# Gated decayed linear attention over 32 heads, then top-2 expert feed-forward

A Trainium2 kernel in raw Bass, and a series of changes to it. Each change is traced through the code, then its result is given.

Each of the five engines runs its own instruction stream, and explicit semaphores carry every cross-engine order. Phase g projects head g into q, k and gate while head g - 1 is attended in eight 128-token chunks; phases 0 to 3 are unrolled, the following ones run in a loop of two phases per trip, and the last head is attended after it. The scalar engine rounds operands to float32r high parts, vector or gpsimd subtracts to get the low parts, and the tensor engine forms each product of split operands from three matmuls. After the heads, `out_tile` finishes the output projection, gpsimd adds the scaled `yacc` to the residual in `xs`, the vector engine adds the last two heads' scaled projection in `x2`, and tiles are normalised in groups of two and transposed. Eight experts then run over the tiles through the four rotating banks of `ps_out`, weighted by a top-2 route computed from the turned logits.

## The inputs

The reference program's inputs, by name, type and shape:

~~~text
L0_attn_hidden_states: float32 [1, 1024, 512]
L0_attn_qkv_w: float32 [12288, 512]
L0_attn_out_w: float32 [512, 4096]
L0_attn_gate_w: float32 [4096, 512]
L0_attn_norm_w: float32 [4096]
L0_ffn_W_gate: float32 [512, 8]
L0_ffn_b_gate: float32 [8]
L0_ffn_W_e: float32 [8, 512, 512]
L0_ffn_b_e: float32 [8, 512]
~~~

## The kernel

This version passes the check below.

~~~python
from contextlib import ExitStack
import numpy as np
import concourse.bass as bass
from concourse import mybir
from concourse.alu_op_type import AluOpType as ALU
F32 = mybir.dt.float32
F32R = mybir.dt.float32r
ACT = mybir.ActivationFunctionType
AX_X = mybir.AxisListType.X
P = 128
TOKENS, HID = 1024, 512
HEADS, HD = 32, 128
EXPERTS, TOP_K = 8, 2
EPS = 1e-5
TILES = TOKENS // P
HC = HID // P
HALF = TOKENS // 2
WCOLS = 3 * HD + 2 * HD
V0 = 3 * HD
BANKS = 6
ORDER = [("q", 0), ("k", 0), ("q", 1), ("k", 1), ("g", 0), ("g", 1)]
COL = {"q": 0, "k": HD, "g": 2 * HD}
PIECES = BANKS * HC // TILES
MASK, QD, KD, BD, NW = 0, HD, 2 * HD, 2 * HD + 1, 2 * HD + 2
CCOLS = 2 * HD + 3
KVN = TILES - 1
LAST = HEADS + 2
FIRST = 4
class Phase:
    def __init__(self, base, reg=None):
        self.base, self.reg, self.half = base, reg, base % 2
    def times(self, n, plus=0):
        c = n * self.base + plus
        return c if self.reg is None else self.reg * (2 * n) + c
    def pair(self, n, plus=0):
        c = n * (self.base // 2) + plus
        return c if self.reg is None else self.reg * n + c
    def flags(self):
        if self.reg is not None:
            return True, True, self.half == 1, True
        g = self.base
        return 1 <= g <= HEADS, g < HEADS, self.half == 1 and 3 <= g < HEADS, g >= 2
def need(eng, semaphore, value):
    if not isinstance(value, int) or value > 0:
        eng.wait_ge(semaphore, value)
def layer(nc, x, weights, experts, head_consts, w_gate, b_gate, b_exp, tri, out):
    with ExitStack() as ctx:
        def sb(name, shape, dt=F32):
            return ctx.enter_context(nc.sbuf_tensor(name, shape, dt))
        def psum(name):
            return ctx.enter_context(nc.psum_tensor(name, [P, 512], F32))
        def sem(name):
            return ctx.enter_context(nc.semaphore(name))
        xs = sb("xs", [P, TILES, HID])
        yacc = sb("yacc", [P, TILES, HID])
        xh = sb("xh", [P, HC, TOKENS], F32R)
        xl = sb("xl", [P, HC, TOKENS], F32R)
        raw = [sb(f"raw{j}", [P, HC, WCOLS]) for j in range(2)]
        wh = [sb(f"wh{j}", [P, HC, WCOLS], F32R) for j in range(2)]
        wl = [sb(f"wl{j}", [P, HC, WCOLS], F32R) for j in range(2)]
        qT = [sb(f"qT{j}", [P, TOKENS]) for j in range(2)]
        kT = [sb(f"kT{j}", [P, TOKENS]) for j in range(2)]
        gT = [sb(f"gT{j}", [P, TOKENS]) for j in range(2)]
        qdT = [sb(f"qdT{j}", [P, TOKENS]) for j in range(2)]
        v = sb("v", [P, TILES, 2 * HD])
        cst = [sb(f"cst{j}", [P, CCOLS]) for j in range(2)]
        kn = sb("kn", [P, HD])
        pm = sb("pm", [P, P])
        kv = [sb(f"kv{j}", [P, HD]) for j in range(2)]
        sq = [sb(f"sq{j}", [P, HALF]) for j in range(2)]
        gt = [sb(f"gt{j}", [P, HALF]) for j in range(2)]
        gh = [sb(f"gh{j}", [P, TOKENS], F32R) for j in range(2)]
        gl = [sb(f"gl{j}", [P, TOKENS], F32R) for j in range(2)]
        sqacc = sb("sqacc", [P, TOKENS])
        ident = sb("ident", [P, P])
        ones = sb("ones", [P, 2])
        stats = sb("stats", [P, TILES, 6])
        mv = sb("mv", [P, TILES, 2])
        var = sb("var", [P, TILES])
        root = sb("root", [P, TILES])
        inv = sb("inv", [P, TILES])
        tmp = sb("tmp", [P, TILES])
        rstd = sb("rstd", [P, TILES])
        rs = sb("rs", [P, TILES])
        negm = sb("negm", [P, TILES])
        wgh = sb("wgh", [P, HC, P], F32R)
        wgl = sb("wgl", [P, HC, P], F32R)
        bg = sb("bg", [EXPERTS, 1])
        tri_sb = sb("tri_sb", [P, EXPERTS, EXPERTS])
        lg = sb("lg", [P, TILES // 2, EXPERTS])
        more = sb("more", [P, TILES // 2, EXPERTS, EXPERTS])
        same = sb("same", [P, TILES // 2, EXPERTS, EXPERTS])
        rank = sb("rank", [P, TILES, EXPERTS])
        route = sb("route", [P, EXPERTS, TILES])
        bias = [v[:, 2 * j:2 * j + 2, :].rearrange("p a b -> p (a b)") for j in range(2)]
        z, relu = gt, sq
        wg = qT[0][:, 0:HC * P].rearrange("p (c n) -> p c n", c=HC)
        lgT = qT[1][0:EXPERTS, :]
        ps_proj = [psum(f"ps_proj{j}") for j in range(2)]
        ps_vo = psum("ps_vo")
        ps_t = psum("ps_t")
        ps_s = psum("ps_s")
        ps_kv = psum("ps_kv")
        ps_o = [psum(f"ps_o{j}") for j in range(2)]
        ps_out = [ps_vo, ps_proj[0], ps_proj[1], ps_kv]
        x_in = [sem(f"x_in{t}") for t in range(TILES)]
        raw_in = [sem(f"raw_in{j}") for j in range(2)]
        cst_in = [sem(f"cst_in{j}") for j in range(2)]
        small_in = sem("small_in")
        bias_in = [sem(f"bias_in{j}") for j in range(2)]
        out_sent = sem("out_sent")
        ident_made = sem("ident_made")
        zeroed = sem("zeroed")
        yacc_zeroed = sem("yacc_zeroed")
        var_ready = sem("var_ready")
        root_ready = sem("root_ready")
        xn_ready = sem("xn_ready")
        xt_done = sem("xt_done")
        xh_ready = sem("xh_ready")
        xl_ready = sem("xl_ready")
        w_hi = [sem(f"w_hi{j}") for j in range(2)]
        w_lo = [sem(f"w_lo{j}") for j in range(2)]
        wg_hi = sem("wg_hi")
        wg_lo = sem("wg_lo")
        proj_done = sem("proj_done")
        proj_ready = sem("proj_ready")
        qd_ready = sem("qd_ready")
        v_done = sem("v_done")
        v_ready = sem("v_ready")
        t_done = sem("t_done")
        kn_ready = sem("kn_ready")
        s_done = sem("s_done")
        pm_ready = sem("pm_ready")
        kv_done = sem("kv_done")
        kv_ready = sem("kv_ready")
        o_done = sem("o_done")
        sq_ready = sem("sq_ready")
        sq_added = sem("sq_added")
        gt_ready = sem("gt_ready")
        gh_ready = sem("gh_ready")
        gl_ready = sem("gl_ready")
        y_done = sem("y_done")
        y_added = sem("y_added")
        y_scaled = sem("y_scaled")
        y_based = sem("y_based")
        x2_ready = sem("x2_ready")
        norm_ready = sem("norm_ready")
        rs_ready = sem("rs_ready")
        logit_ready = sem("logit_ready")
        logit_turned = sem("logit_turned")
        rms_done = sem("rms_done")
        logit_done = sem("logit_done")
        routed = sem("routed")
        f_done = sem("f_done")
        z_ready = sem("z_ready")
        relu_ready = sem("relu_ready")
        f_added = sem("f_added")
        step = sem("step")
        block = ctx.enter_context(nc.Block())
        G1 = TILES // 2
        G2 = 2
        GROUPS = TILES // G2
        SCALED = 3
        SPLITS = HC * (LAST // 2)
        def expert_splits(e):
            return SPLITS + HC * (e // 2 + e % 2)
        def loop(engine):
            return nc.Fori(0, (HEADS - FIRST) // 2, engines=[engine], hint_back_edge=True)
        @block.sync
        def _(sp):
            for t in range(G1):
                sp.dma_start(xs[:, t, :], x[t * P:(t + 1) * P, :]).then_inc(x_in[t], 16)
            sp.dma_start(raw[0][:, :, :], weights[0]).then_inc(raw_in[0], 16)
            for t in range(G1, TILES):
                sp.dma_start(xs[:, t, :], x[t * P:(t + 1) * P, :]).then_inc(x_in[t], 16)
            sp.dma_start(raw[1][:, :, :], weights[1]).then_inc(raw_in[1], 16)
            sp.dma_start(bg[:, :], b_gate).then_inc(small_in, 16)
            sp.dma_start(tri_sb[:, :, :], tri).then_inc(small_in, 16)
            def phase(g):
                attend, project, goes_out, before = g.flags()
                j = g.half
                if project:
                    if before:
                        need(sp, gl_ready, g.times(2, -2))
                    sp.dma_start(cst[j][:, :], head_consts[g.times(1)]).then_inc(cst_in[j], 16)
                    need(sp, w_lo[j], g.pair(HC, HC))
                    sp.dma_start(raw[j][:, :, :], weights[g.times(1, 2)]).then_inc(raw_in[j], 16)
            for g in range(FIRST):
                phase(Phase(g))
            with loop(mybir.EngineType.SP) as r:
                phase(Phase(FIRST, r))
                phase(Phase(FIRST + 1, r))
            sp.wait_ge(o_done, 2 * (HEADS - 1))
            sp.dma_start(wg, w_gate).then_inc(small_in, 16)
            sp.wait_ge(o_done, 2 * HEADS)
            sp.dma_start(bias[0], b_exp[0].broadcast_to([P, HID])).then_inc(bias_in[0], 16)
            sp.wait_ge(w_lo[1], SPLITS)
            sp.dma_start(raw[1][:, :, 0:HID], experts[1]).then_inc(raw_in[1], 16)
            for e in range(EXPERTS):
                if e + 1 < EXPERTS:
                    need(sp, z_ready, TILES * e)
                    sp.dma_start(bias[(e + 1) % 2], b_exp[e + 1].broadcast_to([P, HID])).then_inc(bias_in[(e + 1) % 2], 16)
                if e + 2 < EXPERTS:
                    sp.wait_ge(w_lo[e % 2], expert_splits(e))
                    sp.dma_start(raw[e % 2][:, :, 0:HID], experts[e + 2]).then_inc(raw_in[e % 2], 16)
            for t in range(TILES):
                sp.wait_ge(f_added, TILES * (EXPERTS - 1) + t + 1)
                sp.dma_start(out[t * P:(t + 1) * P, :], xs[:, t, :]).then_inc(out_sent, 16)
            sp.wait_ge(out_sent, 16 * TILES)
        @block.gpsimd
        def _(pool):
            nc.gpsimd.memset(ident[:, :], 0.0).then_inc(ident_made, 1)
            pool.wait_ge(ident_made, 1)
            nc.gpsimd.affine_select(out=ident[:, :], in_=ident[:, :], compare_op=ALU.not_equal, fill=1.0,
                                    base=0, pattern=[[-1, P]], channel_multiplier=1).then_inc(ident_made, 1)
            nc.gpsimd.memset(ones[:, :], 1.0).then_inc(zeroed, 1)
            nc.gpsimd.memset(sqacc[:, :], 0.0).then_inc(zeroed, 1)
            for c in range(HC):
                pool.wait_ge(w_hi[0], c + 1)
                nc.gpsimd.tensor_tensor(wl[0][:, c, :], raw[0][:, c, :], wh[0][:, c, :].bitcast(F32),
                                        ALU.subtract).then_inc(w_lo[0], 1)
            pool.wait_ge(zeroed, 2)
            pool.wait_ge(xt_done, TILES)
            nc.gpsimd.memset(yacc[:, :, :], 0.0).then_inc(yacc_zeroed, 1)
            def add_squares(g, head, k):
                pool.wait_ge(sq_ready, g.times(2, 2 * head + k + 1))
                need(pool, sq_added, g.times(2, 2 * head + k))
                cols = slice(k * HALF, (k + 1) * HALF)
                nc.gpsimd.tensor_tensor(sqacc[:, cols], sqacc[:, cols], sq[k][:, :], ALU.add).then_inc(sq_added, 1)
            def phase(g):
                attend, project, goes_out, before = g.flags()
                j = g.half
                if before:
                    add_squares(g, -2, 1)
                if project:
                    pool.wait_ge(cst_in[j], g.pair(16, 16))
                    for k in range(2):
                        pool.wait_ge(proj_ready, g.times(BANKS, 2 * k + 1))
                        cols = slice(k * HALF, (k + 1) * HALF)
                        nc.gpsimd.tensor_tensor(
                            qdT[j][:, cols].rearrange("p (c i) -> p c i", i=P),
                            qT[j][:, cols].rearrange("p (c i) -> p c i", i=P),
                            cst[j][:, QD:QD + P].unsqueeze(1).broadcast_to([P, HALF // P, P]),
                            ALU.mult).then_inc(qd_ready, 1)
                if attend:
                    add_squares(g, -1, 0)
            for g in range(FIRST):
                phase(Phase(g))
            with loop(mybir.EngineType.Pool) as r:
                phase(Phase(FIRST, r))
                phase(Phase(FIRST + 1, r))
            for g in (HEADS, HEADS + 1):
                phase(Phase(g))
            for t in range(TILES):
                if t < SCALED:
                    pool.wait_ge(y_scaled, t + 1)
                else:
                    pool.wait_ge(rs_ready, 1)
                    nc.gpsimd.tensor_scalar(yacc[:, t, :], yacc[:, t, :], rs[:, t:t + 1], None,
                                            ALU.mult).then_inc(y_scaled, 1)
                    pool.wait_ge(y_scaled, t + 1)
                nc.gpsimd.tensor_tensor(xs[:, t, :], xs[:, t, :], yacc[:, t, :], ALU.add).then_inc(y_based, 1)
            for n in range(EXPERTS * TILES):
                t = n % TILES
                pool.wait_ge(relu_ready, n + 1)
                if n >= TILES:
                    pool.wait_ge(f_added, n - TILES + 1)
                else:
                    pool.wait_ge(xn_ready, TILES + t + 1)
                nc.gpsimd.tensor_tensor(xs[:, t, :], xs[:, t, :], relu[n % 2][:, :], ALU.add).then_inc(f_added, 1)
        @block.scalar
        def _(act):
            def roots(cols, count):
                act.wait_ge(var_ready, count)
                nc.scalar.activation(root[:, cols], var[:, cols], ACT.Sqrt).then_inc(root_ready, 1)
            def x_hi(n):
                t = n % TILES
                act.wait_ge(xt_done, n + 1)
                nc.scalar.activation(xh[:, :, t * P:(t + 1) * P],
                                     ps_o[n % 2][:, :].rearrange("p (c i) -> p c i", i=P),
                                     ACT.Copy).then_inc(xh_ready, 1)
            def w_hi_chunk(j, c, cols=WCOLS):
                nc.scalar.activation(wh[j][:, c, 0:cols], raw[j][:, c, 0:cols], ACT.Copy).then_inc(w_hi[j], 1)
            def phase(g):
                attend, project, goes_out, before = g.flags()
                j = g.half
                prev = 1 - j
                def squares(head, k):
                    act.wait_ge(o_done, g.times(2, 2 * head + k + 1))
                    need(act, sq_added, g.times(2, 2 * head + k - 1))
                    nc.scalar.activation(sq[k][:, :], ps_o[k][:, :], ACT.Square).then_inc(sq_ready, 1)
                def gated_hi(head, k):
                    m = (j + head) % 2
                    act.wait_ge(gt_ready, g.times(2, 2 * head + k + 1))
                    nc.scalar.activation(gh[m][:, k * HALF:(k + 1) * HALF], gt[k][:, :], ACT.Copy,
                                         scale=cst[m][:, NW:NW + 1]).then_inc(gh_ready, 1)
                for s in range(TILES):
                    if attend:
                        if s == 0:
                            act.wait_ge(cst_in[prev], g.pair(16, 16 * j))
                        act.wait_ge(t_done, g.times(TILES, s + 1 - TILES))
                        nc.scalar.activation(kn[:, :], ps_t[:, 0:HD], ACT.Copy,
                                             scale=cst[prev][:, KD:KD + 1]).then_inc(kn_ready, 1)
                    if project and j == 0 and s >= 1:
                        act.wait_ge(v_done, g.pair(TILES, s))
                        nc.scalar.activation(v[:, s - 1, :], ps_vo[:, 0:2 * HD], ACT.Silu).then_inc(v_ready, 1)
                    if g.reg is None and g.base == 0 and s == 2:
                        for t in range(G1, TILES):
                            x_hi(t)
                    if before and s == 0:
                        squares(-2, 1)
                    if before and s == 1:
                        if j == 0:
                            need(act, y_done, g.pair(TILES, -TILES))
                        gated_hi(-2, 1)
                    if attend and s == 4:
                        squares(-1, 0)
                    if attend and s == 5:
                        if goes_out:
                            act.wait_ge(y_done, g.pair(TILES, 4 - TILES))
                        gated_hi(-1, 0)
                    if project:
                        for b, (what, th) in enumerate(ORDER):
                            if (HC * b + HC - 1) // PIECES != s:
                                continue
                            act.wait_ge(proj_done, g.times(BANKS, b + 1))
                            if what == "g" and before:
                                act.wait_ge(gt_ready, g.times(2, -2))
                            dst = {"q": qT, "k": kT, "g": gT}[what][j][:, th * HALF:(th + 1) * HALF]
                            src = ps_proj[b % 2][:, :]
                            if what == "g":
                                nc.scalar.activation(dst, src, ACT.Tanh, scale=0.5).then_inc(proj_ready, 1)
                            else:
                                nc.scalar.activation(dst, src, ACT.Silu).then_inc(proj_ready, 1)
                    if s % 2 == 0 and g.times(1) is not None and (g.reg is not None or g.base + 1 < LAST):
                        if s == 0:
                            act.wait_ge(raw_in[prev], g.pair(16, 16 + 16 * j))
                            if j == 1:
                                act.wait_ge(v_done, g.pair(TILES, TILES))
                            elif before:
                                act.wait_ge(proj_done, g.times(BANKS))
                                need(act, y_done, g.pair(TILES, -TILES))
                        w_hi_chunk(prev, s // 2)
                if project and j == 0:
                    act.wait_ge(v_done, g.pair(TILES, TILES))
                    nc.scalar.activation(v[:, TILES - 1, :], ps_vo[:, 0:2 * HD], ACT.Silu).then_inc(v_ready, 1)
            roots(slice(0, G1), 1)
            act.wait_ge(raw_in[0], 16)
            for c in range(HC):
                w_hi_chunk(0, c)
                x_hi(c)
            roots(slice(G1, TILES), 2)
            for g in range(FIRST):
                phase(Phase(g))
            with loop(mybir.EngineType.Activation) as r:
                phase(Phase(FIRST, r))
                phase(Phase(FIRST + 1, r))
            for g in (HEADS, HEADS + 1):
                phase(Phase(g))
            roots(slice(0, TILES), 3)
            act.wait_ge(small_in, 3 * 16)
            nc.scalar.activation(wgh[:, :, :], wg, ACT.Copy).then_inc(wg_hi, 1)
            act.wait_ge(rs_ready, 1)
            def scale_y(t):
                nc.scalar.activation(yacc[:, t, :], yacc[:, t, :], ACT.Copy,
                                     scale=rs[:, t:t + 1]).then_inc(y_scaled, 1)
            def x2_norm(m):
                roots(slice(m * G2, (m + 1) * G2), 4 + m)
                act.wait_ge(norm_ready, m + 1)
                for t in range(m * G2, (m + 1) * G2):
                    nc.scalar.activation(yacc[:, t, :], xs[:, t, :], ACT.Identity, bias=negm[:, t:t + 1],
                                         scale=rstd[:, t:t + 1]).then_inc(xn_ready, 1)
            def logits(k):
                act.wait_ge(logit_done, k + 1)
                nc.scalar.activation(lgT[:, k * HALF:(k + 1) * HALF], ps_s[0:EXPERTS, :], ACT.Identity,
                                     bias=bg[:, :]).then_inc(logit_ready, 1)
            def weigh(e, t):
                n = TILES * e + t
                if e == 0 and t % (TILES // 2) == 0:
                    act.wait_ge(routed, 2 * t // TILES + 1)
                act.wait_ge(z_ready, n + 1)
                if n >= 2:
                    act.wait_ge(f_added, n - 1)
                nc.scalar.activation(relu[n % 2][:, :], z[n % 2][:, :], ACT.Relu,
                                     scale=route[:, e, t:t + 1]).then_inc(relu_ready, 1)
            def w_hi_expert(e, c):
                j = e % 2
                if c == 0:
                    act.wait_ge(raw_in[j], 16 * (LAST // 2 + e // 2 + e % 2))
                    if e >= 2:
                        act.wait_ge(f_done, TILES * (e - 1))
                    else:
                        act.wait_ge(y_done, TILES * HEADS // 2)
                w_hi_chunk(j, c, HID)
            for t in range(SCALED):
                scale_y(t)
            for m in range(GROUPS):
                x2_norm(m)
                for t in range(m * G2, (m + 1) * G2):
                    x_hi(TILES + t)
            logits(0)
            for t in range(TILES):
                if t in (1, 2, 3, 5):
                    w_hi_expert(1, {1: 0, 2: 1, 3: 2, 5: 3}[t])
                if t == TILES // 2:
                    logits(1)
                weigh(0, t)
            for e in range(1, EXPERTS):
                for t in range(TILES):
                    if t % 2 == 0 and e + 1 < EXPERTS:
                        w_hi_expert(e + 1, t // 2)
                    weigh(e, t)
        @block.vector
        def _(dve):
            links = [0]
            def link(ins):
                links[0] += 1
                ins.then_inc(step, 1)
                dve.wait_ge(step, links[0])
            def inverse_root(cols, count, dst):
                dve.wait_ge(root_ready, count)
                link(nc.vector.reciprocal(inv[:, cols], root[:, cols]))
                link(nc.vector.tensor_tensor(tmp[:, cols], inv[:, cols], inv[:, cols], ALU.mult))
                link(nc.vector.tensor_tensor(tmp[:, cols], tmp[:, cols], var[:, cols], ALU.mult))
                link(nc.vector.tensor_scalar(tmp[:, cols], tmp[:, cols], -0.5, 1.5, ALU.mult, ALU.add))
                link(nc.vector.tensor_tensor(dst[:, cols], inv[:, cols], tmp[:, cols], ALU.mult))
            def norm_stats(t):
                link(nc.vector.bn_stats(stats[:, t, :], xs[:, t, :]))
                link(nc.vector.bn_aggr(mv[:, t, :], stats[:, t, :]))
            def variances(cols):
                nc.vector.tensor_scalar(var[:, cols], mv[:, cols, 1], EPS, None, ALU.add).then_inc(var_ready, 1)
            def normalise(cols, count):
                inverse_root(cols, count, rstd)
                for t in range(cols.start, cols.stop):
                    nc.vector.tensor_scalar(yacc[:, t, :], xs[:, t, :], mv[:, t, 0:1], rstd[:, t:t + 1],
                                            ALU.subtract, ALU.mult).then_inc(xn_ready, 1)
            def x_lo(n):
                t = n % TILES
                dve.wait_ge(xh_ready, n + 1)
                cols = slice(t * P, (t + 1) * P)
                nc.vector.tensor_tensor(xl[:, :, cols], ps_o[n % 2][:, :].rearrange("p (c i) -> p c i", i=P),
                                        xh[:, :, cols].bitcast(F32), ALU.subtract).then_inc(xl_ready, 1)
            def w_lo_chunk(j, c, count, cols=WCOLS):
                dve.wait_ge(w_hi[j], count)
                nc.vector.tensor_tensor(wl[j][:, c, 0:cols], raw[j][:, c, 0:cols],
                                        wh[j][:, c, 0:cols].bitcast(F32), ALU.subtract).then_inc(w_lo[j], 1)
            def phase(g):
                attend, project, goes_out, before = g.flags()
                j = g.half
                prev = 1 - j
                def gated(head, k):
                    m = (j + head) % 2
                    dve.wait_ge(sq_ready, g.times(2, 2 * head + k + 1))
                    dve.wait_ge(proj_ready, g.times(BANKS, BANKS * head + 5 + k))
                    nc.vector.scalar_tensor_tensor(gt[k][:, :], gT[m][:, k * HALF:(k + 1) * HALF], 1.0,
                                                   ps_o[k][:, :], ALU.add, ALU.mult).then_inc(gt_ready, 1)
                def gated_lo(head, k):
                    m = (j + head) % 2
                    cols = slice(k * HALF, (k + 1) * HALF)
                    dve.wait_ge(gh_ready, g.times(2, 2 * head + k + 1))
                    nc.vector.scalar_tensor_tensor(gl[m][:, cols], gt[k][:, :], cst[m][:, NW:NW + 1],
                                                   gh[m][:, cols].bitcast(F32),
                                                   ALU.mult, ALU.subtract).then_inc(gl_ready, 1)
                def add_y(t):
                    if g.reg is None and g.base == 3 and t == 0:
                        dve.wait_ge(yacc_zeroed, 1)
                    dve.wait_ge(y_done, g.pair(TILES, t + 1 - TILES))
                    nc.vector.tensor_tensor(yacc[:, t, :], yacc[:, t, :], ps_vo[:, :], ALU.add).then_inc(y_added, 1)
                for s in range(TILES):
                    if attend:
                        if s == 0:
                            dve.wait_ge(cst_in[prev], g.pair(16, 16 * j))
                        dve.wait_ge(s_done, g.times(TILES, s + 1 - TILES))
                        nc.vector.tensor_tensor(pm[:, :], ps_s[:, 0:P], cst[prev][:, MASK:MASK + P],
                                                ALU.mult).then_inc(pm_ready, 1)
                    if goes_out and s >= 1:
                        add_y(s - 1)
                    if before and s == 0:
                        gated(-2, 1)
                    if attend and s == 4:
                        gated(-1, 0)
                    if before and s == 1:
                        gated_lo(-2, 1)
                    if attend and s == 5:
                        gated_lo(-1, 0)
                    if attend and s < KVN:
                        dve.wait_ge(kv_done, g.times(KVN, s + 1 - KVN))
                        if s == 0:
                            nc.vector.tensor_copy(kv[1][:, :], ps_kv[:, 0:HD]).then_inc(kv_ready, 1)
                        else:
                            dve.wait_ge(kv_ready, g.times(KVN, s - KVN))
                            nc.vector.scalar_tensor_tensor(kv[(s + 1) % 2][:, :], kv[s % 2][:, :],
                                                           cst[prev][:, BD:BD + 1], ps_kv[:, 0:HD],
                                                           ALU.mult, ALU.add).then_inc(kv_ready, 1)
                    if s % 2 == 1 and (g.reg is not None or g.base + 1 < LAST):
                        c = s // 2
                        w_lo_chunk(prev, c, g.pair(HC, c + 1 + HC * j))
                if goes_out:
                    add_y(TILES - 1)
            first, second = slice(0, G1), slice(G1, TILES)
            for t in range(G1):
                dve.wait_ge(x_in[t], 16)
                norm_stats(t)
            variances(first)
            normalise(first, 1)
            for t in range(G1):
                dve.wait_ge(x_in[G1 + t], 16)
                norm_stats(G1 + t)
                x_lo(t)
            variances(second)
            normalise(second, 2)
            for t in range(G1, TILES):
                x_lo(t)
            for g in range(FIRST):
                phase(Phase(g))
            with loop(mybir.EngineType.DVE) as r:
                phase(Phase(FIRST, r))
                phase(Phase(FIRST + 1, r))
            for g in (HEADS, HEADS + 1):
                phase(Phase(g))
            dve.wait_ge(rms_done, 1)
            nc.vector.tensor_scalar(var[:, :], ps_t[:, 0:2 * TILES:2], 1.0 / (HEADS * HD), EPS,
                                    ALU.mult, ALU.add).then_inc(var_ready, 1)
            inverse_root(slice(0, TILES), 3, rs)
            nc.vector.tensor_scalar(rs[:, :], rs[:, :], 0.5, None, ALU.mult).then_inc(rs_ready, 1)
            dve.wait_ge(rs_ready, 1)
            dve.wait_ge(wg_hi, 1)
            nc.vector.tensor_tensor(wgl[:, :, :], wg, wgh[:, :, :].bitcast(F32), ALU.subtract).then_inc(wg_lo, 1)
            def x2(t):
                dve.wait_ge(y_done, TILES * (HEADS // 2 - 1) + t + 1)
                dve.wait_ge(y_based, t + 1)
                nc.vector.scalar_tensor_tensor(xs[:, t, :], ps_out[t % 4][:, :], rs[:, t:t + 1], xs[:, t, :],
                                               ALU.mult, ALU.add).then_inc(x2_ready, 1)
                dve.wait_ge(x2_ready, t + 1)
            def choose(k):
                n = TILES // 2
                grid = [P, n, EXPERTS, EXPERTS]
                dve.wait_ge(logit_turned, k + 1)
                link(nc.vector.tensor_copy(lg[:, :, :].rearrange("p t e -> p (t e)"), ps_t[:, 0:n * EXPERTS]))
                other = lg[:, :, :].unsqueeze(2).broadcast_to(grid)
                own = lg[:, :, :].unsqueeze(3).broadcast_to(grid)
                link(nc.vector.tensor_tensor(more[:, :, :, :], other, own, ALU.is_gt))
                link(nc.vector.tensor_tensor(same[:, :, :, :], other, own, ALU.is_equal))
                link(nc.vector.tensor_tensor(same[:, :, :, :], same[:, :, :, :],
                                             tri_sb[:, :, :].unsqueeze(1).broadcast_to(grid), ALU.mult))
                link(nc.vector.tensor_tensor(more[:, :, :, :], more[:, :, :, :], same[:, :, :, :], ALU.add))
                link(nc.vector.tensor_reduce(rank[:, k * n:(k + 1) * n, :], more[:, :, :, :], AX_X, ALU.add))
                nc.vector.tensor_scalar(route[:, :, k * n:(k + 1) * n].rearrange("p e t -> p t e"),
                                        rank[:, k * n:(k + 1) * n, :], TOP_K - 0.5, 1.0 / TOP_K,
                                        ALU.is_lt, ALU.mult).then_inc(routed, 1)
            def add_bias(e, t):
                n = TILES * e + t
                if t == 0:
                    dve.wait_ge(bias_in[e % 2], 16 * (e // 2 + 1))
                dve.wait_ge(f_done, n + 1)
                if n >= 2:
                    dve.wait_ge(relu_ready, n - 1)
                nc.vector.tensor_tensor(z[n % 2][:, :], ps_out[n % 4][:, :], bias[e % 2],
                                        ALU.add).then_inc(z_ready, 1)
            def w_lo_expert(e, c):
                w_lo_chunk(e % 2, c, expert_splits(e) - HC + c + 1, HID)
            for m in range(GROUPS):
                cols = slice(m * G2, (m + 1) * G2)
                for t in range(cols.start, cols.stop):
                    x2(t)
                    norm_stats(t)
                variances(cols)
                if m >= 1:
                    for t in range(cols.start - G2, cols.start):
                        x_lo(TILES + t)
                inverse_root(cols, 4 + m, rstd)
                nc.vector.scalar_tensor_tensor(negm[:, cols], mv[:, cols, 0], -1.0, rstd[:, cols],
                                               ALU.mult, ALU.mult).then_inc(norm_ready, 1)
            for t in range(TILES - G2, TILES):
                x_lo(TILES + t)
            add_bias(0, 0)
            add_bias(0, 1)
            choose(0)
            for t in range(2, 5):
                add_bias(0, t)
                w_lo_expert(1, t - 2)
            choose(1)
            w_lo_expert(1, HC - 1)
            for t in range(5, TILES):
                add_bias(0, t)
            for e in range(1, EXPERTS):
                for t in range(TILES):
                    if t % 2 == 1 and e + 1 < EXPERTS:
                        w_lo_expert(e + 1, t // 2)
                    add_bias(e, t)
        @block.tensor
        def _(pe):
            def three(ps, stat, mov, first, last):
                nc.tensor.matmul(ps, stat[0], mov[1], start=first, stop=False)
                nc.tensor.matmul(ps, stat[0], mov[0], start=False, stop=False)
                return nc.tensor.matmul(ps, stat[1], mov[0], start=False, stop=last)
            def transpose_x(n):
                t = n % TILES
                pe.wait_ge(xn_ready, n + 1)
                if n >= 2:
                    pe.wait_ge(xl_ready, n - 1)
                for c in range(HC):
                    last = nc.tensor.transpose(ps_o[n % 2][:, c * P:(c + 1) * P],
                                               yacc[:, t, c * P:(c + 1) * P], ident[:, :])
                last.then_inc(xt_done, 1)
            def phase(g):
                attend, project, goes_out, before = g.flags()
                j = g.half
                prev = 1 - j
                for s in range(TILES):
                    tile = slice(s * P, (s + 1) * P)
                    if g.reg is None and g.base == 0 and s == 2:
                        for t in range(G1, TILES):
                            transpose_x(t)
                    if attend:
                        if s % 4 == 0:
                            pe.wait_ge(proj_ready, g.times(BANKS, s // 2 + 2 - BANKS))
                        need(pe, kn_ready, g.times(TILES, s - TILES))
                        nc.tensor.transpose(ps_t[:, 0:HD], kT[prev][:, tile], ident[:, :]).then_inc(t_done, 1)
                        need(pe, pm_ready, g.times(TILES, s - TILES))
                        nc.tensor.matmul(ps_s[:, 0:P], kT[prev][:, tile], qT[prev][:, tile],
                                         start=True, stop=True).then_inc(s_done, 1)
                    if project:
                        for n in range(PIECES * s, PIECES * (s + 1)):
                            b, c = n // HC, n % HC
                            what, th = ORDER[b]
                            if g.reg is None and g.base == 0 and c == 0 and b in (0, 2):
                                pe.wait_ge(xl_ready, G1 if b == 0 else TILES)
                            if b == 0:
                                pe.wait_ge(w_lo[j], g.pair(HC, c + 1))
                            if c == 0:
                                need(pe, proj_ready, g.times(BANKS, b - 1))
                            w = slice(COL[what], COL[what] + HD)
                            x0 = slice(th * HALF, (th + 1) * HALF)
                            last = three(ps_proj[b % 2][:, :], (wh[j][:, c, w], wl[j][:, c, w]),
                                         (xh[:, c, x0], xl[:, c, x0]), c == 0, c == HC - 1)
                            if c == HC - 1:
                                last.then_inc(proj_done, 1)
                    if attend:
                        vs = v[:, s, prev * HD:(prev + 1) * HD]
                        if s < KVN:
                            pe.wait_ge(kn_ready, g.times(TILES, s + 1 - TILES))
                            need(pe, kv_ready, g.times(KVN, s - KVN))
                            if s == 1 and j == 1:
                                pe.wait_ge(v_ready, g.pair(TILES, TILES))
                            nc.tensor.matmul(ps_kv[:, 0:HD], kn[:, :], vs, start=True, stop=True).then_inc(kv_done, 1)
                        o = ps_o[s // 4][:, (s % 4) * P:(s % 4 + 1) * P]
                        if s % 4 == 0:
                            need(pe, gt_ready, g.times(2, s // 4 - 3))
                        pe.wait_ge(pm_ready, g.times(TILES, s + 1 - TILES))
                        last = nc.tensor.matmul(o, vs, pm[:, :], start=True, stop=s == 0)
                        if s:
                            pe.wait_ge(kv_ready, g.times(KVN, s - KVN))
                            if s in (1, 4):
                                pe.wait_ge(qd_ready, g.times(2, s // 4 - 1))
                            last = nc.tensor.matmul(o, kv[s % 2][:, :], qdT[prev][:, tile], start=False, stop=True)
                        if s % 4 == 3:
                            last.then_inc(o_done, 1)
                    if project and j == 0:
                        if s == 0:
                            pe.wait_ge(w_lo[0], g.pair(HC, HC))
                            need(pe, y_added, g.pair(TILES, -TILES))
                        else:
                            pe.wait_ge(v_ready, g.pair(TILES, s))
                        for c in range(HC):
                            w = slice(V0, V0 + 2 * HD)
                            last = three(ps_vo[:, 0:2 * HD], (xh[:, c, tile], xl[:, c, tile]),
                                         (wh[0][:, c, w], wl[0][:, c, w]), c == 0, c == HC - 1)
                        last.then_inc(v_done, 1)
                    if goes_out:
                        if s == 0:
                            pe.wait_ge(w_lo[1], g.pair(HC, HC))
                            if project:
                                pe.wait_ge(v_ready, g.pair(TILES, TILES))
                        else:
                            pe.wait_ge(y_added, g.pair(TILES, s - TILES))
                        if s % 4 == 0:
                            pe.wait_ge(gl_ready, g.times(2, s // 4 - 3))
                        for m in range(2):
                            w = slice(V0, V0 + 2 * HD)
                            last = three(ps_vo[:, :].rearrange("p (a b) -> p a b", a=2),
                                         (gh[m][:, tile], gl[m][:, tile]),
                                         (wh[1][:, 2 * m:2 * m + 2, w], wl[1][:, 2 * m:2 * m + 2, w]),
                                         m == 0, m == 1)
                        last.then_inc(y_done, 1)
            pe.wait_ge(ident_made, 2)
            for t in range(G1):
                transpose_x(t)
            for g in range(FIRST):
                phase(Phase(g))
            with loop(mybir.EngineType.PE) as r:
                phase(Phase(FIRST, r))
                phase(Phase(FIRST + 1, r))
            phase(Phase(HEADS))
            def out_tile(t):
                if t == 0:
                    pe.wait_ge(w_lo[1], SPLITS)
                    pe.wait_ge(kv_ready, KVN * HEADS)
                if t % 4 == 0:
                    pe.wait_ge(gl_ready, 2 * HEADS - 1 + t // 4)
                if t >= 4:
                    pe.wait_ge(x2_ready, t - 3)
                tile = slice(t * P, (t + 1) * P)
                w = slice(V0, V0 + 2 * HD)
                for m in range(2):
                    last = three(ps_out[t % 4][:, :].rearrange("p (a b) -> p a b", a=2),
                                 (gh[m][:, tile], gl[m][:, tile]),
                                 (wh[1][:, 2 * m:2 * m + 2, w], wl[1][:, 2 * m:2 * m + 2, w]), m == 0, m == 1)
                last.then_inc(y_done, 1)
            for t in range(2):
                out_tile(t)
            pe.wait_ge(sq_added, 2 * HEADS)
            pe.wait_ge(zeroed, 2)
            pe.wait_ge(kn_ready, HEADS * TILES)
            for t in range(TILES):
                last = nc.tensor.matmul(ps_t[:, 2 * t:2 * t + 2], sqacc[:, t * P:(t + 1) * P], ones[:, :],
                                        start=True, stop=True)
            last.then_inc(rms_done, 1)
            for t in range(2, TILES):
                out_tile(t)
            def expert_tile(e, t):
                n = TILES * e + t
                if t == 0:
                    pe.wait_ge(w_lo[e % 2], expert_splits(e))
                if e == 0:
                    pe.wait_ge(xl_ready, TILES + t + 1)
                if n < 4:
                    pe.wait_ge(x2_ready, TILES - 3 + n)
                else:
                    pe.wait_ge(z_ready, n - 3)
                for c in range(HC):
                    tile = slice(t * P, (t + 1) * P)
                    last = three(ps_out[n % 4][:, :], (xh[:, c, tile], xl[:, c, tile]),
                                 (wh[e % 2][:, c, 0:HID], wl[e % 2][:, c, 0:HID]), c == 0, c == HC - 1)
                last.then_inc(f_done, 1)
            def logits(k):
                if k == 0:
                    pe.wait_ge(wg_lo, 1)
                    pe.wait_ge(pm_ready, HEADS * TILES)
                pe.wait_ge(xl_ready, TILES + (k + 1) * TILES // 2)
                if k:
                    pe.wait_ge(logit_ready, k)
                half = slice(k * HALF, (k + 1) * HALF)
                for c in range(HC):
                    last = three(ps_s[:, :], (wgh[:, c, :], wgl[:, c, :]), (xh[:, c, half], xl[:, c, half]),
                                 c == 0, c == HC - 1)
                last.then_inc(logit_done, 1)
            def turn_logits(k):
                pe.wait_ge(logit_ready, k + 1)
                if k:
                    pe.wait_ge(routed, k)
                for m in range(TILES // 2):
                    last = nc.tensor.transpose(ps_t[:, EXPERTS * m:EXPERTS * (m + 1)],
                                               lgT[:, k * HALF + m * P:k * HALF + (m + 1) * P],
                                               ident[0:EXPERTS, 0:EXPERTS])
                last.then_inc(logit_turned, 1)
            for t in range(4):
                transpose_x(TILES + t)
            expert_tile(0, 0)
            transpose_x(TILES + 4)
            expert_tile(0, 1)
            transpose_x(TILES + 5)
            logits(0)
            transpose_x(TILES + 6)
            expert_tile(0, 2)
            transpose_x(TILES + 7)
            turn_logits(0)
            for t in (3, 4, 5):
                expert_tile(0, t)
            logits(1)
            expert_tile(0, 6)
            turn_logits(1)
            expert_tile(0, 7)
            for e in range(1, EXPERTS):
                for t in range(TILES):
                    expert_tile(e, t)
def head_constants():
    layer_idx, n_layers = 1, 32
    base = 1.0 / 2.0 ** (8.0 / HEADS)
    factor = 1.0 - layer_idx / (n_layers - 1 + 1e-05) + 1e-05
    slope = (base ** (np.arange(HEADS) + 1.0) * factor)[:, None, None]
    r = np.arange(P) + 1.0
    diff = r[None, :] - r[:, None]
    mask = np.where(diff >= 0, np.exp(-slope * np.maximum(diff, 0)), 0.0)
    qd = np.broadcast_to(np.exp(-slope * r), (HEADS, P, P))
    kd = np.exp(-slope * (P - r)[:, None])
    bd = np.broadcast_to(np.exp(-slope * P), (HEADS, P, 1))
    return np.concatenate([mask, qd, kd, bd], axis=2).astype(np.float32)
def kernel(**inputs):
    import concourse.bacc as bacc
    from concourse.bass_utils import run_bass_kernel_spmd
    a = {k.split("_", 1)[1]: np.asarray(val) for k, val in inputs.items()}
    x = np.ascontiguousarray(a["attn_hidden_states"]).reshape(TOKENS, HID)
    def transposed(w):
        return w.T.reshape(HC, P, -1).transpose(1, 0, 2)
    qkv = a["attn_qkv_w"].reshape(HEADS, 3, HD, HID)
    gate = a["attn_gate_w"].reshape(HEADS, HD, HID)
    out_w = a["attn_out_w"]
    weights = np.zeros((LAST, P, HC, WCOLS), np.float32)
    for g in range(LAST):
        if g < HEADS:
            weights[g, :, :, 0:HD] = transposed(qkv[g, 0])
            weights[g, :, :, HD:2 * HD] = transposed(qkv[g, 1])
            weights[g, :, :, 2 * HD:3 * HD] = transposed(gate[g])
            if g % 2 == 0:
                weights[g, :, :, V0:V0 + HD] = transposed(qkv[g, 2])
                weights[g, :, :, V0 + HD:V0 + 2 * HD] = transposed(qkv[g + 1, 2])
        if g % 2 == 1 and g >= 3:
            for m in range(2):
                h = g - 3 + m
                w = out_w[:, h * HD:(h + 1) * HD].T
                weights[g, :, 2 * m:2 * m + 2, V0:V0 + 2 * HD] = w.reshape(HD, 2, 2 * HD)
    experts = a["ffn_W_e"].reshape(EXPERTS, HC, P, HID).transpose(0, 2, 1, 3)
    weights[HEADS, :, :, 0:HID] = experts[0]
    w_gate = np.zeros((P, HC, P), np.float32)
    w_gate[:, :, 0:EXPERTS] = a["ffn_W_gate"].reshape(HC, P, EXPERTS).transpose(1, 0, 2)
    norm_w = a["attn_norm_w"].reshape(HEADS, HD, 1)
    consts = np.concatenate([head_constants(), norm_w], axis=2)
    tri = np.broadcast_to(np.tril(np.ones((EXPERTS, EXPERTS), np.float32), -1), (P, EXPERTS, EXPERTS))
    arrays = {
        "x": x, "weights": weights, "experts": experts, "head_consts": consts,
        "w_gate": w_gate, "b_gate": a["ffn_b_gate"].reshape(EXPERTS, 1),
        "b_exp": a["ffn_b_e"].reshape(EXPERTS, 1, HID),
        "tri": tri,
    }
    arrays = {k: np.ascontiguousarray(val) for k, val in arrays.items()}
    nc = bacc.Bacc("TRN2", target_bir_lowering=False, num_devices=1)
    aps = [nc.dram_tensor(k, val.shape, F32, kind="ExternalInput").ap() for k, val in arrays.items()]
    out = nc.dram_tensor("out", (TOKENS, HID), F32, kind="ExternalOutput").ap()
    layer(nc, *aps, out)
    r = run_bass_kernel_spmd(nc, [arrays], core_ids=[0])
    return r.results[0]["out"].reshape(1, TOKENS, HID)
~~~

## The check

Each version is built for the chip and then run in the instruction-level simulator with its race detector on. The run must end, and the outputs must be finite and agree with the reference within bounds. A version can fail by a data race (a PSUM bank conflict among them), a semaphore race, a deadlock, NaN or inf, wrong values, a read of memory that it has not written, or a refusal by the build. The simulator fills memory that was never written with NaN and refuses most reads of bytes that still belong to an earlier tile.

## Change 1, to the kernel above

~~~diff
--- before.py
+++ after.py
@@ -160,7 +160,6 @@
         G1 = TILES // 2
         G2 = 2
         GROUPS = TILES // G2
-        SCALED = 3
         SPLITS = HC * (LAST // 2)
         def expert_splits(e):
             return SPLITS + HC * (e // 2 + e % 2)
@@ -252,13 +251,7 @@
             for g in (HEADS, HEADS + 1):
                 phase(Phase(g))
             for t in range(TILES):
-                if t < SCALED:
-                    pool.wait_ge(y_scaled, t + 1)
-                else:
-                    pool.wait_ge(rs_ready, 1)
-                    nc.gpsimd.tensor_scalar(yacc[:, t, :], yacc[:, t, :], rs[:, t:t + 1], None,
-                                            ALU.mult).then_inc(y_scaled, 1)
-                    pool.wait_ge(y_scaled, t + 1)
+                pool.wait_ge(y_scaled, t + 1)
                 nc.gpsimd.tensor_tensor(xs[:, t, :], xs[:, t, :], yacc[:, t, :], ALU.add).then_inc(y_based, 1)
             for n in range(EXPERTS * TILES):
                 t = n % TILES
@@ -392,16 +385,21 @@
                     else:
                         act.wait_ge(y_done, TILES * HEADS // 2)
                 w_hi_chunk(j, c, HID)
-            for t in range(SCALED):
+            for t in range(3):
                 scale_y(t)
             for m in range(GROUPS):
+                for t in range(2 * m + 3, min(2 * m + 5, TILES)):
+                    scale_y(t)
                 x2_norm(m)
                 for t in range(m * G2, (m + 1) * G2):
                     x_hi(TILES + t)
-            logits(0)
+                if m == 2:
+                    logits(0)
+                if m >= 2:
+                    w_hi_expert(1, m - 2)
             for t in range(TILES):
-                if t in (1, 2, 3, 5):
-                    w_hi_expert(1, {1: 0, 2: 1, 3: 2, 5: 3}[t])
+                if t in (1, 3):
+                    w_hi_expert(1, 2 + t // 2)
                 if t == TILES // 2:
                     logits(1)
                 weigh(0, t)
@@ -754,18 +752,20 @@
                                                lgT[:, k * HALF + m * P:k * HALF + (m + 1) * P],
                                                ident[0:EXPERTS, 0:EXPERTS])
                 last.then_inc(logit_turned, 1)
-            for t in range(4):
+            for t in range(3):
                 transpose_x(TILES + t)
             expert_tile(0, 0)
-            transpose_x(TILES + 4)
+            transpose_x(TILES + 3)
             expert_tile(0, 1)
-            transpose_x(TILES + 5)
+            for t in (4, 5):
+                transpose_x(TILES + t)
             logits(0)
+            expert_tile(0, 2)
+            turn_logits(0)
             transpose_x(TILES + 6)
-            expert_tile(0, 2)
+            expert_tile(0, 3)
             transpose_x(TILES + 7)
-            turn_logits(0)
-            for t in (3, 4, 5):
+            for t in (4, 5):
                 expert_tile(0, t)
             logits(1)
             expert_tile(0, 6)
~~~

The change gives all scaling of yacc to the scalar engine, interleaves scale_y with x2_norm, moves logits(0) and two expert splits into the group loop, and reorders the tensor engine's transposes and expert tiles. Two things are to be checked: whether logit_done can reach 1 without scalar work queued behind logits(0), and whether each scale_y(t) is issued before the x2_norm that depends on it through y_scaled and y_based.

The scalar `logits(0)` stands in group 2, behind `x_hi(12)` and `x_hi(13)`, and waits for `logit_done` at 1. On the tensor queue its counterpart follows transposes 8 to 13 and expert tiles 0 and 1, and waits for `xl_ready` at 12. Transpose 13 needs `xn_ready` at 14, and `x2_norm(0)` to `x2_norm(2)` give 8 + 6 = 14. Expert tile 1 needs `x2_ready` at 6, from `x2(5)`; that call and `x_lo(11)` lie in vector group 2. Transposes 14 and 15 come only after `turn_logits(0)`, so no scalar work behind `logits(0)` is needed.

`x2_norm(m)` needs `x2(2m + 1)`, which waits for `y_based` at 2m + 2, and gpsimd raises that only after `y_scaled` reaches 2m + 2. The groups therefore need 2, 4, 6 and 8 scalings. Three calls stand before the loop, and `range(2 * m + 3, min(2 * m + 5, TILES))` adds two, two, one and none, so 5, 7, 8 and 8 are queued ahead of each `x2_norm(m)`. With one engine making all the increments in tile order, count t + 1 means that tile t is scaled.

Verdict: it passes the check.

Result: the version passed the check.

## Change 2, on top of change 1

~~~diff
--- before.py
+++ after.py
@@ -297,9 +297,6 @@
                     if project and j == 0 and s >= 1:
                         act.wait_ge(v_done, g.pair(TILES, s))
                         nc.scalar.activation(v[:, s - 1, :], ps_vo[:, 0:2 * HD], ACT.Silu).then_inc(v_ready, 1)
-                    if g.reg is None and g.base == 0 and s == 2:
-                        for t in range(G1, TILES):
-                            x_hi(t)
                     if before and s == 0:
                         squares(-2, 1)
                     if before and s == 1:
@@ -343,6 +340,8 @@
                 w_hi_chunk(0, c)
                 x_hi(c)
             roots(slice(G1, TILES), 2)
+            for t in range(G1, TILES):
+                x_hi(t)
             for g in range(FIRST):
                 phase(Phase(g))
             with loop(mybir.EngineType.Activation) as r:
@@ -395,11 +394,8 @@
                     x_hi(TILES + t)
                 if m == 2:
                     logits(0)
-                if m >= 2:
-                    w_hi_expert(1, m - 2)
+                w_hi_expert(1, m)
             for t in range(TILES):
-                if t in (1, 3):
-                    w_hi_expert(1, 2 + t // 2)
                 if t == TILES // 2:
                     logits(1)
                 weigh(0, t)
@@ -569,16 +565,16 @@
                 inverse_root(cols, 4 + m, rstd)
                 nc.vector.scalar_tensor_tensor(negm[:, cols], mv[:, cols, 0], -1.0, rstd[:, cols],
                                                ALU.mult, ALU.mult).then_inc(norm_ready, 1)
+                if m == 2:
+                    add_bias(0, 0)
+                w_lo_expert(1, m)
+            choose(0)
             for t in range(TILES - G2, TILES):
                 x_lo(TILES + t)
-            add_bias(0, 0)
-            add_bias(0, 1)
-            choose(0)
-            for t in range(2, 5):
+            for t in range(1, 4):
                 add_bias(0, t)
-                w_lo_expert(1, t - 2)
+            add_bias(0, 4)
             choose(1)
-            w_lo_expert(1, HC - 1)
             for t in range(5, TILES):
                 add_bias(0, t)
             for e in range(1, EXPERTS):
@@ -705,7 +701,7 @@
                                  (gh[m][:, tile], gl[m][:, tile]),
                                  (wh[1][:, 2 * m:2 * m + 2, w], wl[1][:, 2 * m:2 * m + 2, w]), m == 0, m == 1)
                 last.then_inc(y_done, 1)
-            for t in range(2):
+            for t in range(3):
                 out_tile(t)
             pe.wait_ge(sq_added, 2 * HEADS)
             pe.wait_ge(zeroed, 2)
@@ -714,7 +710,7 @@
                 last = nc.tensor.matmul(ps_t[:, 2 * t:2 * t + 2], sqacc[:, t * P:(t + 1) * P], ones[:, :],
                                         start=True, stop=True)
             last.then_inc(rms_done, 1)
-            for t in range(2, TILES):
+            for t in range(3, TILES):
                 out_tile(t)
             def expert_tile(e, t):
                 n = TILES * e + t
@@ -752,25 +748,19 @@
                                                lgT[:, k * HALF + m * P:k * HALF + (m + 1) * P],
                                                ident[0:EXPERTS, 0:EXPERTS])
                 last.then_inc(logit_turned, 1)
-            for t in range(3):
+            for t in range(2):
                 transpose_x(TILES + t)
-            expert_tile(0, 0)
-            transpose_x(TILES + 3)
-            expert_tile(0, 1)
-            for t in (4, 5):
+            for t in range(2, TILES):
                 transpose_x(TILES + t)
-            logits(0)
-            expert_tile(0, 2)
-            turn_logits(0)
-            transpose_x(TILES + 6)
-            expert_tile(0, 3)
-            transpose_x(TILES + 7)
-            for t in (4, 5):
-                expert_tile(0, t)
+                expert_tile(0, t - 2)
+                if t == 4:
+                    logits(0)
+                if t == 5:
+                    turn_logits(0)
             logits(1)
-            expert_tile(0, 6)
+            expert_tile(0, TILES - 2)
             turn_logits(1)
-            expert_tile(0, 7)
+            expert_tile(0, TILES - 1)
             for e in range(1, EXPERTS):
                 for t in range(TILES):
                     expert_tile(e, t)
~~~

The change moves the second-half x_hi calls ahead of phase 0, puts expert 1's splits into the group loops, and reorders out_tile, transposes and expert tiles. Two things are to be checked: whether xt_done can pass G1 without a v_ready increment queued behind those x_hi calls, and whether w_lo_expert(1, m) waits for a w_hi[1] count whose y_done condition needs no later x2.

`transpose_x(0)` to `transpose_x(3)` bring `xt_done` to 4. Transposes 4 to 7 still sit in the tensor engine's phase 0 at `s == 2`. Ahead of them, at s = 1, stands `pe.wait_ge(v_ready, g.pair(TILES, s))`, a wait for 1. The first increment of `v_ready` is the scalar engine's Silu at s = 1 of phase 0. That queue now reaches `x_hi(4)` before phase 0, and `x_hi(4)` waits for `xt_done` at 5.

The circle is closed. The scalar engine waits for transpose 4, transpose 4 stands behind the tensor engine's wait for `v_ready`, and that increment stands behind `x_hi(4)`. The vector engine's `x_lo(4)` waits for `xh_ready` at 5 and gpsimd for `xt_done` at 8, so both stop too.

The second place holds a second fault. In group 0 `w_lo_expert(1, 0)` waits for `w_hi[1]` at 69, and `w_hi_expert(1, 0)` waits for `y_done` at 128. `out_tile(6)` needs `x2(2)`, which is queued behind that vector wait, so `y_done` would stop at 126. Phase 0 comes earlier on every engine, so the first circle is met first.

Verdict: it deadlocks.

Result: the version deadlocked.

~~~text
DeadlockException: Deadlock detected!
simulate(): machine quiescent with 50 timeline(s) still parked — deadlock:
  core 0 I-1345: parked on SemWait { wait: SyncWait { sync_type: semaphore, id: 123, ant_name: Some("xh_ready"), wait_mode: sem_ge_imm, wait_value: Some(5), wait_reg: None }, receive_overhead_ns: 7 }
  core 0 I-1347: parked on DeviceAcquire { device: Engine { engine: DVE, component: WAIT_STAGE }, role: OTHER, parts: DeviceParts { mask: 65535, mode: 0 } }
  core 0 I-1349: parked on DeviceAcquire { device: Engine { engine: DVE, component: WAIT_STAGE }, role: OTHER, parts: DeviceParts { mask: 65535, mode: 0 } }
  core 0 I-1351: parked on DeviceAcquire { device: Engine { engine: DVE, component: WAIT_STAGE }, role: OTHER, parts: DeviceParts { mask: 65535, mode: 0 } }
[cut]
~~~

## Change 3, to the kernel above

~~~diff
--- before.py
+++ after.py
@@ -64,8 +64,8 @@
         qdT = [sb(f"qdT{j}", [P, TOKENS]) for j in range(2)]
         v = sb("v", [P, TILES, 2 * HD])
         cst = [sb(f"cst{j}", [P, CCOLS]) for j in range(2)]
-        kn = sb("kn", [P, HD])
-        pm = sb("pm", [P, P])
+        kn_sb = sb("kn", [P, HD])
+        pm_sb = sb("pm", [P, P])
         kv = [sb(f"kv{j}", [P, HD]) for j in range(2)]
         sq = [sb(f"sq{j}", [P, HALF]) for j in range(2)]
         gt = [sb(f"gt{j}", [P, HALF]) for j in range(2)]
@@ -164,6 +164,9 @@
         SPLITS = HC * (LAST // 2)
         def expert_splits(e):
             return SPLITS + HC * (e // 2 + e % 2)
+        def chunk_buffers(project):
+            own = (ps_t, ps_s, kn_sb, pm_sb)
+            return [own] if project else [own, (ps_proj[0], ps_proj[1], kT[0][:, 0:HD], kT[0][:, HD:HD + P])]
         def loop(engine):
             return nc.Fori(0, (HEADS - FIRST) // 2, engines=[engine], hint_back_edge=True)
         @block.sync
@@ -299,7 +302,9 @@
                         if s == 0:
                             act.wait_ge(cst_in[prev], g.pair(16, 16 * j))
                         act.wait_ge(t_done, g.times(TILES, s + 1 - TILES))
-                        nc.scalar.activation(kn[:, :], ps_t[:, 0:HD], ACT.Copy,
+                        turns = chunk_buffers(project)
+                        pst, _, kn, _ = turns[s % len(turns)]
+                        nc.scalar.activation(kn[:, :], pst[:, 0:HD], ACT.Copy,
                                              scale=cst[prev][:, KD:KD + 1]).then_inc(kn_ready, 1)
                     if project and j == 0 and s >= 1:
                         act.wait_ge(v_done, g.pair(TILES, s))
@@ -471,7 +476,9 @@
                         if s == 0:
                             dve.wait_ge(cst_in[prev], g.pair(16, 16 * j))
                         dve.wait_ge(s_done, g.times(TILES, s + 1 - TILES))
-                        nc.vector.tensor_tensor(pm[:, :], ps_s[:, 0:P], cst[prev][:, MASK:MASK + P],
+                        turns = chunk_buffers(project)
+                        _, pss, _, pm = turns[s % len(turns)]
+                        nc.vector.tensor_tensor(pm[:, :], pss[:, 0:P], cst[prev][:, MASK:MASK + P],
                                                 ALU.mult).then_inc(pm_ready, 1)
                     if goes_out and s >= 1:
                         add_y(s - 1)
@@ -607,19 +614,33 @@
                 attend, project, goes_out, before = g.flags()
                 j = g.half
                 prev = 1 - j
+                turns = chunk_buffers(project)
+                def scores(s):
+                    pst, pss = turns[s % len(turns)][0:2]
+                    if s == 1 and not project:
+                        pe.wait_ge(proj_ready, BANKS * HEADS)
+                    cols = slice(s * P, (s + 1) * P)
+                    used = max(s + 1 - len(turns), 0) - TILES
+                    need(pe, kn_ready, g.times(TILES, used))
+                    nc.tensor.transpose(pst[:, 0:HD], kT[prev][:, cols], ident[:, :]).then_inc(t_done, 1)
+                    need(pe, pm_ready, g.times(TILES, used))
+                    nc.tensor.matmul(pss[:, 0:P], kT[prev][:, cols], qT[prev][:, cols],
+                                     start=True, stop=True).then_inc(s_done, 1)
                 for s in range(TILES):
                     tile = slice(s * P, (s + 1) * P)
+                    kn, pm = turns[s % len(turns)][2:4]
                     if g.reg is None and g.base == 0 and s == 2:
                         for t in range(G1, TILES):
                             transpose_x(t)
                     if attend:
                         if s % 4 == 0:
                             pe.wait_ge(proj_ready, g.times(BANKS, s // 2 + 2 - BANKS))
-                        need(pe, kn_ready, g.times(TILES, s - TILES))
-                        nc.tensor.transpose(ps_t[:, 0:HD], kT[prev][:, tile], ident[:, :]).then_inc(t_done, 1)
-                        need(pe, pm_ready, g.times(TILES, s - TILES))
-                        nc.tensor.matmul(ps_s[:, 0:P], kT[prev][:, tile], qT[prev][:, tile],
-                                         start=True, stop=True).then_inc(s_done, 1)
+                        if project:
+                            scores(s)
+                        else:
+                            for ahead in ((0, 1) if s == 0 else (s + 1,)):
+                                if ahead < TILES:
+                                    scores(ahead)
                     if project:
                         for n in range(PIECES * s, PIECES * (s + 1)):
                             b, c = n // HC, n % HC
@@ -696,6 +717,8 @@
                 if t == 0:
                     pe.wait_ge(w_lo[1], SPLITS)
                     pe.wait_ge(kv_ready, KVN * HEADS)
+                    pe.wait_ge(kn_ready, TILES * HEADS)
+                    pe.wait_ge(pm_ready, TILES * HEADS)
                 if t % 4 == 0:
                     pe.wait_ge(gl_ready, 2 * HEADS - 1 + t // 4)
                 if t >= 4:
@@ -716,7 +739,7 @@
                 last = nc.tensor.matmul(ps_t[:, 2 * t:2 * t + 2], sqacc[:, t * P:(t + 1) * P], ones[:, :],
                                         start=True, stop=True)
             last.then_inc(rms_done, 1)
-            for t in range(2, TILES):
+            for t in range(2, TILES - 1):
                 out_tile(t)
             def expert_tile(e, t):
                 n = TILES * e + t
@@ -754,7 +777,10 @@
                                                lgT[:, k * HALF + m * P:k * HALF + (m + 1) * P],
                                                ident[0:EXPERTS, 0:EXPERTS])
                 last.then_inc(logit_turned, 1)
-            for t in range(4):
+            for t in range(2):
+                transpose_x(TILES + t)
+            out_tile(TILES - 1)
+            for t in range(2, 4):
                 transpose_x(TILES + t)
             expert_tile(0, 0)
             transpose_x(TILES + 4)
~~~

The change gives the last head's attention a second buffer set from ps_proj and kT[0], issues scores one chunk ahead, and moves out_tile(TILES - 1) behind two transposes. Two things are to be checked: whether every kn and pm write follows the matmul that last read that buffer, and whether ps_proj is free of its earlier readers when scores and later out_tile write it.

With `project` true there is one buffer set, and `scores(s)` follows iteration s - 1's matmuls on `kn` and `pm`. In the last head two sets alternate: iteration s issues `scores(s + 1)`, again after iteration s - 1's matmuls, the last readers of the set that chunk s + 1 takes. The `kn` write waits for that chunk's `t_done` and the `pm` write for its `s_done`. The Trainium skill's page "TensorE: Matmul & The Clock Gate" states that MATMULs complete in program order, so both counts follow those reads. Chunk 1's counts likewise follow the previous phase's reads of `kT[0]` as keys.

`scores(1)` is the first to write `ps_proj` after the projections, and it waits for `proj_ready` at 6 × 32 = 192, when every projection has been read. From s = 2, `used` is s - 9, so `kn_ready` and `pm_ready` are awaited at 247 + s, exactly through chunk s - 2. `out_tile(0)` awaits both at 256, so `out_tile(1)` and `out_tile(2)` find both banks read. `out_tile(TILES - 1)` writes `ps_kv`; the two transposes before it need group 0's normalised tiles and `xl_ready` at 7 and 8, counts met at the start of the kernel.

Verdict: it passes the check.

Result: the version passed the check.

## Change 4, on top of change 1

~~~diff
--- before.py
+++ after.py
@@ -395,11 +395,8 @@
                     x_hi(TILES + t)
                 if m == 2:
                     logits(0)
-                if m >= 2:
-                    w_hi_expert(1, m - 2)
+                w_hi_expert(1, m)
             for t in range(TILES):
-                if t in (1, 3):
-                    w_hi_expert(1, 2 + t // 2)
                 if t == TILES // 2:
                     logits(1)
                 weigh(0, t)
@@ -569,16 +566,18 @@
                 inverse_root(cols, 4 + m, rstd)
                 nc.vector.scalar_tensor_tensor(negm[:, cols], mv[:, cols, 0], -1.0, rstd[:, cols],
                                                ALU.mult, ALU.mult).then_inc(norm_ready, 1)
+                if m == 2:
+                    add_bias(0, 0)
+                if m >= 2:
+                    w_lo_expert(1, m - 2)
+            choose(0)
             for t in range(TILES - G2, TILES):
                 x_lo(TILES + t)
-            add_bias(0, 0)
-            add_bias(0, 1)
-            choose(0)
-            for t in range(2, 5):
+            for t in range(1, 5):
                 add_bias(0, t)
-                w_lo_expert(1, t - 2)
+                if t in (2, 4):
+                    w_lo_expert(1, 1 + t // 2)
             choose(1)
-            w_lo_expert(1, HC - 1)
             for t in range(5, TILES):
                 add_bias(0, t)
             for e in range(1, EXPERTS):
~~~

The change issues one w_hi_expert(1, m) per group on the scalar engine, starts w_lo_expert and add_bias(0, 0) inside the vector group loop, and puts choose(0) before the last x_lo calls. Two things are to be checked: whether the y_done count that w_hi_expert(1, 0) awaits needs no scalar work queued behind it, and whether logit_turned can reach 1 before the last two x_lo calls.

`w_hi_expert(1, 0)` waits for `y_done` at 128: the phases give 15 × 8 = 120 and `out_tile` gives 8. `out_tile(7)` waits for `x2_ready` at 4, from `x2(3)` in vector group 1. That call needs `y_based` and so `y_scaled` at 4, and `scale_y(3)` stands ahead of `x2_norm(0)`. Vector group 0, in front of it, needs `root_ready` at 4, raised inside `x2_norm(0)`. `x_hi(8)` and `x_hi(9)`, also ahead, wait for transposes that follow `out_tile(7)` and need `xn_ready` at 10, again from `x2_norm(0)`. Nothing behind the wait is required.

On the tensor queue `turn_logits(0)` stands before `transpose_x(TILES + 6)`. Its predecessors need `xl_ready` at 12, from `x_lo(11)` in vector group 2, and `x2_ready` at 7, from `x2(6)` in group 3; it needs `logit_ready` at 1 from scalar group 2. Expert tiles 0 to 2 have n below 4 and await no `z_ready`. `x_lo(14)` and `x_lo(15)` supply counts 15 and 16, first asked for by `logits(1)`. The vector queue's earlier `w_lo_expert` waits, 69 and 70, are met by scalar groups 0 and 1.

Verdict: it passes the check.

Result: the version passed the check.

## Change 5, on top of change 3

~~~diff
--- before.py
+++ after.py
@@ -304,6 +304,8 @@
                         act.wait_ge(t_done, g.times(TILES, s + 1 - TILES))
                         turns = chunk_buffers(project)
                         pst, _, kn, _ = turns[s % len(turns)]
+                        if not project:
+                            need(act, kv_done, g.times(KVN, s - 1 - KVN))
                         nc.scalar.activation(kn[:, :], pst[:, 0:HD], ACT.Copy,
                                              scale=cst[prev][:, KD:KD + 1]).then_inc(kn_ready, 1)
                     if project and j == 0 and s >= 1:
@@ -352,8 +354,10 @@
             roots(slice(0, G1), 1)
             act.wait_ge(raw_in[0], 16)
             for c in range(HC):
-                w_hi_chunk(0, c)
                 x_hi(c)
+                if c != 1:
+                    w_hi_chunk(0, max(c - 1, 0))
+            w_hi_chunk(0, HC - 1)
             roots(slice(G1, TILES), 2)
             for g in range(FIRST):
                 phase(Phase(g))
~~~

The change makes the scalar engine wait on kv_done before each kn write of the last head, and issues the first x_hi calls ahead of the chunk splits of wh[0]. Two things are to be checked: whether each awaited kv_done count is reachable with only the kn chunks already written, and whether the w_hi[0] increments still follow chunk order, each chunk split once.

Phases 1 to 31 run seven kv matmuls each, so `kv_done` is 217 before the last head, whose chunk c raises it to 218 + c. The new wait, `g.times(KVN, s - 1 - KVN)`, is 7 × 32 + s - 8 = 216 + s. Chunks 0 and 1 ask for 216 and 217, counts of earlier heads. From s = 2 the wait asks for kv matmul s - 2. That matmul needs `kn` chunk s - 2, and `scores(s - 1)` before it asks `kn_ready` and `pm_ready` only through chunk s - 3. Its `kv_ready` count needs vector updates through chunk s - 3, fed by scalar work of iterations up to s - 3. The largest count is 223 of 224.

In the start loop c = 0 splits chunk `max(c - 1, 0)` = 0, c = 1 splits none, c = 2 splits chunk 1, c = 3 splits chunk 2, and the line after the loop splits chunk 3. The increments of `w_hi[0]` thus stand for chunks 0, 1, 2, 3, matching gpsimd's wait for c + 1 before subtracting chunk c. `x_hi(c)` waits for `xt_done`; transposes 2 and 3 need `xn_ready` at 3 and 4 besides `x_lo(0)` and `x_lo(1)`, never `wh[0]`.

Verdict: it passes the check.

Result: the version passed the check.
